# A change to a kernel

A Trainium2 kernel in raw Bass. Each change is traced through the code before it is run; then its result is given, and at the end why.

## The inputs

From the reference program:

~~~python
kernel_name = 'mk_conv_seq_d2_conv_nhwc256_r2_77eefb'
~~~

The reference program's inputs, by name, type and shape:

~~~text
x: float32 [2, 128, 128, 128]
L0_conv_n1_g: float32 [128]
L0_conv_n1_b: float32 [128]
L0_conv_n2_g: float32 [128]
L0_conv_n2_b: float32 [128]
L0_conv_w1: float32 [2, 8, 16, 16]
L0_conv_b1: float32 [2, 8, 16]
L0_conv_w2: float32 [2, 8, 16, 16]
L0_conv_b2: float32 [2, 8, 16]
L0_conv_mw1: float32 [128, 512]
L0_conv_mb1: float32 [512]
L0_conv_mw2: float32 [512, 128]
L0_conv_mb2: float32 [128]
L1_conv_n1_g: float32 [128]
L1_conv_n1_b: float32 [128]
L1_conv_n2_g: float32 [128]
L1_conv_n2_b: float32 [128]
L1_conv_w1: float32 [2, 8, 16, 16]
L1_conv_b1: float32 [2, 8, 16]
L1_conv_w2: float32 [2, 8, 16, 16]
L1_conv_b2: float32 [2, 8, 16]
L1_conv_mw1: float32 [128, 512]
L1_conv_mb1: float32 [512]
L1_conv_mw2: float32 [512, 128]
L1_conv_mb2: float32 [128]
~~~

## The kernel

This version passes the check below. Parts that the changes do not touch are left out, as marked.

~~~python
from contextlib import ExitStack
import numpy as np
import concourse.bass as bass
from concourse import mybir
F32 = mybir.dt.float32
F32R = mybir.dt.float32r
I32 = mybir.dt.int32
ALU = mybir.AluOpType
ACT = mybir.ActivationFunctionType
P = 128
IMAGES, LAYERS = 2, 2
# ... lines 12 to 18 stand in the diff
ROWS = 4
TILES = H // ROWS
TOK = ROWS * W
GROUP = 4
CGROUPS = C // GROUP
BATCHES = KWS // GROUP
UNITS = 2 * BATCHES + 2
# ... lines 26 to 30 left out
STEPS = [(layer, image) for layer in range(LAYERS) for image in range(IMAGES)]
LAG = 2
PAIRS = TILES // 2
RS = PAIRS + 1
Z_POOL = TILES - 2
BATCH = (2, 4, 4, 5, 5, 5, 4, 3)
# ... lines 37 to 41 left out
EVEN = KWS + 1
# ... lines 43 to 45 left out
SOON = 24
V_DVE = SOON // 2 + 2
V_ACT = CGROUPS - V_DVE
# ... lines 49 to 55 stand in the diff
HELD_BANK = (6, 7, 0, 2)
def row_of():
    h = np.arange(P)
    h[:HALF], h[HALF] = np.arange(1, HALF + 1), 0
    return h
def dft_constants():
    n = np.arange(P, dtype=np.float64)
    h = row_of().astype(np.float64)
    turn = 2 * np.pi / P
# ... lines 65 to 70 left out
    fh = np.concatenate([np.cos(turn * np.outer(h, k)), np.sin(turn * np.outer(h, k[1:-1]))], 1) * scale
    k_of = np.concatenate([k, -k[1:-1]])
    ih = np.concatenate([np.cos(turn * np.outer(k_of, h[:HALF + 1])),
                         np.sin(turn * np.outer(k_of, -h[HALF + 1:]))], 1) * scale
    de = 2 * np.stack([cos, -sin], 2)[:, :KWS]
    do = 2 * np.stack([-sin, -cos], 2)[:, :KWS]
# ... lines 77 to 86 stand in the diff
        self.eng, self.sem, self.base, self.trip, self.n = eng, sem, 0, None, 0
    def add(self, ins):
        ins.then_inc(self.sem, 1)
        self.n += 1
    def settle(self):
        at = self.base + self.n
        self.eng.wait_ge(self.sem, at if self.trip is None else self.trip * self.per + at)
    def enter(self, trip, per, first):
        self.base, self.n, self.trip, self.per = self.base + self.n - first * per, 0, trip, per
    def leave(self, end):
        assert self.n == self.per, self.n
        self.base, self.n, self.trip = self.base + end * self.per, 0, None
def afno(nc, x, consts, params, out):
    ctx = ExitStack()
    with ctx:
        top = [(nc.sbuf_base + 63) // 64 * 64]
        def at(name, shape, offset, dtype=F32):
            return nc.alloc_sbuf_tensor_at(name, shape, dtype, offset=offset)
        def size(shape):
            return int(np.prod(shape[1:])) * 4
        def sb(name, shape, dtype=F32):
            offset = top[0]
            top[0] = (offset + size(shape) + 31) // 32 * 32
            return at(name, shape, offset, dtype)
        def sem(name):
            return ctx.enter_context(nc.semaphore(name))
        work_at = top[0]
        first = sb("first", [P, H, C])
        work_end = top[0]
        arena_at = [0, 0]
        arena = [None, None]
        for i in range(2):
            arena_at[i] = top[0]
# ... lines 120 to 126 stand in the diff
        def spec_of(s):
            return spectra[(s + 1) % 2]
        def y_of(s):
            return columns_of[s % 2]
        def v_of(s):
            return paired[(s + 1) % 2]
        def resid_of(s):
            return arena[s % 2]
# ... lines 135 to 145 stand in the diff
        gain1 = sb("gain1", [P, C])
        columns = sb("columns", [P, 2 + CHUNKS])
        gain2, beta2, mb1 = columns[:, 0:1], columns[:, 1:2], columns[:, 2:]
        mb1f = sb("mb1f", [P, LAYERS, CHUNKS])
        stats = sb("stats", [P, 2, 4 * ROWS, 3])
        rstd = sb("rstd", [P, 2, 4 * ROWS])
# ... lines 152 to 156 left out
        mw1raw = at("mw1raw", [P, LATENT], xout_at + size([P, ROWS, C]))
        o = work_at
        gsb = at("gsb", [P, 2, GROUP, P], o); o += size(gsb.shape)
        usb = at("usb", [P, 2, GROUP, P], o); o += size(usb.shape)
# ... lines 161 to 167 stand in the diff
        o = work_at
        xnext = at("xnext", [P, 4, ROWS, C], o); o += size(xnext.shape)
        gz = at("gz", [P, 4, ROWS, C], o); o += size(gz.shape)
        hn = at("hn", [P, 2, ROWS, C], o); o += size(hn.shape)
        gel = at("gel", [P, 2, CHUNKS, TOK], o); o += size(gel.shape)
# ... lines 173 to 186 left out
        pva = at("pva", [P, PB * ROWS], o); o += size(pva.shape)
        pn0 = at("pn0", [P, PB * ROWS], o); o += size(pn0.shape)
        ps = ctx.enter_context(nc.psum_tensor("ps", [P, 8, 512], F32))
        between = nc.dram_tensor("between", [IMAGES, H, W, C], F32).ap()
        aside = nc.dram_tensor("aside", [IMAGES, TILES, W, ROWS, C], F32).ap()
# ... lines 192 to 197 stand in the diff
        s1_mm, a_act, a_dve = (sem(n) for n in ("s1_mm", "a_act", "a_dve"))
        s2_mm, m1_mm, m2_mm = sem("s2_mm"), sem("m1_mm"), sem("m2_mm")
        g_out, e_out, u_out, o_out, v_out, y_done = (
            sem(n) for n in ("g_out", "e_out", "u_out", "o_out", "v_out", "y_done"))
        t_edge, x_mm = sem("t_edge"), sem("x_mm")
        ih_mm, v_act, v_dve = sem("ih_mm"), sem("v_act"), sem("v_dve")
        mlp_w, mlp_b_mm, mlp_b = sem("mlp_w"), sem("mlp_b_mm"), sem("mlp_b")
        iw_mm, h2_done, rs_done = sem("iw_mm"), sem("h2_done"), sem("rs_done")
        iw_soon = sem("iw_soon")
        hn_done, t_mm, hi_out, lo_out = sem("hn_done"), sem("t_mm"), sem("hi_out"), sem("lo_out")
        f1_mm, gelu_out, f2_mm, x_out, mb2_done, z_new = (
            sem("f1_mm"), sem("gelu_out"), sem("f2_mm"), sem("x_out"), sem("mb2_done"), sem("z_new"))
        xn_in = [sem(f"xn_in{i}") for i in range(4)]
        x_st = [sem(f"x_st{i}") for i in range(2)]
        last_in, row0_in, row0_st = sem("last_in"), sem("row0_in"), sem("row0_st")
        early_st, late_st = sem("early_st"), sem("late_st")
        gz_st = [sem(f"gz_st{i}") for i in range(4)]
        resid_in = [sem(f"resid_in{i}") for i in range(3)]
        dve_own, pool_own = sem("dve_own"), sem("pool_own")
# ... lines 217 to 223 left out
        def transfers(sp, dram, tile, j, r, done, row0, store):
            last = isinstance(j, int) and 4 * j + r == TILES - 1
# ... lines 226 to 229 left out
            for far, near, signal in whole:
                sp.dma_start(far if store else near, near if store else far).then_inc(signal, 16)
        block = ctx.enter_context(nc.Block())
        def inverse_std(dve, chain, m2, v, y, t):
# ... lines 234 to 247 left out
            chain.add(dve.tensor_tensor(t, t, v, ALU.mult))
            chain.settle()
            chain.add(dve.scalar_tensor_tensor(y, t, 1.5, y, ALU.add, ALU.mult))
            chain.settle()
        def spectrum_of(n):
# ... lines 253 to 260 stand in the diff
        def zrow(s, h):
            return rows_of(s)[:, :, bass.ds(h, 1), :].rearrange("p t h e -> p t (h e)")
        RESID_IN = (16 * 4, 16 * 4, 16 * (TILES - 8))
        def by_row(tile):
            return tile.rearrange("p h (t e) -> p h t e", e=2)
        def ztile(s, h0):
            return rows_of(s)[:, :, bass.ds(h0, ROWS), :].rearrange("p t h e -> p h t e")
        def gains(g):
            return pairs(g).unsqueeze(1).to_broadcast([P, ROWS, C // 2, 2])
# ... lines 270 to 286 stand in the diff
                sp.dma_start(mw1raw[:, :], params[layer]["mw1"]).then_inc(raw_in, 16)
                sp.dma_start(columns[:, :], params[layer]["columns"]).then_inc(raw_in, 16)
            def load_mlp(layer):
                p = params[layer]
                sp.dma_start(mw2[:, layer], p["mw2"].rearrange("(m k) c -> k m c", m=CHUNKS)).then_inc(mlp_in, 16)
                sp.dma_start(mb2rep[:, :], p["mb2"].to_broadcast([P, C])).then_inc(mlp_in, 16)
            def load_first(b, a, n, h):
                sp.dma_start(first[:, a:a + n, :], rows(source[0], h, n)).then_inc(x_in[b], 16)
            at_row = [ROWS * sum(BATCH[:b]) for b in range(len(BATCH) + 1)]
            for b in range(len(BATCH)):
                lo, hi = at_row[b], at_row[b + 1]
                if lo <= HALF < hi:
                    load_first(b, lo, HALF - lo, lo + 1)
                    sp.dma_start(first[:, HALF, :], source[0][0]).then_inc(row0_in, 16)
                    load_first(b, HALF + 1, hi - HALF - 1, HALF + 1)
# ... lines 302 to 307 stand in the diff
            turns = sorted(range(TILES), key=lambda t: t if t < R_DVE else 2 * (t - R_DVE) + 1)
            for t in turns:
                if t < R_DVE:
                    sp.wait_ge(r_dve, t + 1)
                else:
                    sp.wait_ge(r_done, t - R_DVE + 1)
                sp.dma_start(aside[0, slot_of(t)], first[:, ROWS * t:ROWS * t + ROWS, :]).then_inc(
                    early_st if t < EARLY else late_st, 16)
            def put_aside(s, j, r):
                sp.wait_ge(r_done, R_POOL0 + TILES * s + 4 * j + r + 1)
                to = aside[(s + 1) % 2, bass.ds(4 * j + r, 1)].rearrange("t w h c -> w (t h) c")
                sp.dma_start(to, gz[:, r]).then_inc(gz_st[r], 16)
            for s, (layer, _) in enumerate(STEPS):
                last = s == len(STEPS) - 1
                if s:
                    for i in range(2):
                        sp.wait_ge(x_st[i], 16 * (TILES // 2 * s - i))
                    sp.wait_ge(row0_st, 16 * (s - 1))
                    for r in range(4):
                        sp.wait_ge(gz_st[r], 16 * (TILES // 4) * s)
                else:
                    sp.wait_ge(early_st, 16 * EARLY)
                    sp.wait_ge(late_st, 16 * (TILES - EARLY))
                if s % IMAGES == 0:
                    load_raw(layer)
                sp.wait_ge(y_done, (UNITS + 1) * (s + 1))
                if s % IMAGES == 0:
# ... lines 335 to 341 stand in the diff
                def load_last():
                    for r in (2, 3):
                        transfers(sp, source[s + 1], xlast[:, r - 2], TILES // 4 - 1, r, last_in, row0_in, False)
                def store(j, r):
                    sp.wait_ge(x_out, X_CREDIT + TILES * s + 4 * j + r + 1)
# ... lines 347 to 350 left out
                for n in range(TILES):
                    sp.wait_ge(ih_mm, CGROUPS * s + n + 1)
                    sp.dma_start(resid_of(s)[:, ROWS * n:ROWS * n + ROWS, :], aside[s % 2, n]).then_inc(
                        resid_in[min(n // 4, 2)], 16)
                if s:
                    sp.wait_ge(x_out, X_CREDIT + TILES * s)
# ... lines 357 to 379 left out
            for i in range(2):
                sp.wait_ge(x_st[i], 16 * (TILES // 2) * len(STEPS))
            sp.wait_ge(row0_st, 16 * len(STEPS))
        @block.tensor
# ... lines 384 to 394 stand in the diff
                    pe.wait_ge(a_act, cg + 1)
                elif cg % 2:
                    pe.wait_ge(a_dve, CGROUPS // 2 * (s - 1) + cg // 2 + 1)
                else:
                    pe.wait_ge(a_act, CGROUPS + CGROUPS // 2 * (s - 1) + cg // 2 + 1)
            def dft_w(s):
# ... lines 401 to 410 left out
                for cg in range(CGROUPS):
# ... lines 412 to 415 left out
                    for i in range(GROUP):
                        mm = pe.matmul(ps[:, 2 + cg % 4, P * i:P * i + P], rows_of(s)[:, (GROUP * cg + i) // 2, :, i % 2], FW,
                                       start=True, stop=True)
                    mm.then_inc(s1_mm, 1)
            def dft_h(s, n):
                g, q = spectrum_of(n), n % 2
                b = g // 2
                if g >= 2:
# ... lines 424 to 468 stand in the diff
                pe.wait_ge(x_out, X_CREDIT + TILES * s - (s > 0))
                dft_h(s, 0)
                for cg in (CGROUPS - 2, CGROUPS - 1):
                    evicted(s, cg)
# ... lines 473 to 496 stand in the diff
                mm.then_inc(x_mm, 1)
            def turned(s, cg):
                if cg > SOON + 3:
                    pe.wait_ge(v_act, V_ACT * s + cg // 2 + 1 + (cg - SOON - 3) // 2)
                elif cg % 2:
# ... lines 502 to 504 left out
            def first_pair(s, a, b):
# ... lines 506 to 512 left out
                for bank, m, h0 in ((6, DE, 0), (7, DO, H - ROWS)):
                    dst = ps[:, bank - (2 if a else 0), 0:ROWS * GROUP * (b - a)]
                    mm = pe.matmul(dst, m, v_of(s)[:, t, h0:h0 + ROWS, :], start=True, stop=True)
                mm.then_inc(iw_soon if a == 0 else iw_mm, 1)
            def idft_h(s):
                pe.wait_ge(y_done, (UNITS + 1) * (s + 1) - 1)
                for cg in range(CGROUPS):
                    if cg == CGROUPS // 2:
                        pe.wait_ge(y_done, (UNITS + 1) * (s + 1))
                    if cg >= 4:
                        turned(s, cg - 4)
                    for i in range(GROUP):
                        ch, q = place(GROUP * cg + i)
                        mm = pe.matmul(ps[:, cg % 4, P * i:P * i + P],
# ... lines 527 to 530 left out
            def mlp_bias(s):
                pe.wait_ge(raw_in, RAW_IN * (s // IMAGES + 1))
                for m in range(CHUNKS):
                    mm = pe.matmul(ps[:, 3, m:m + 1], mw1raw[:, P * m:P * m + P], beta2[:, 0:1],
                                   start=(m == 0), stop=(m == CHUNKS - 1), skip_group_check=True)
                mm.then_inc(mlp_b_mm, 1)
            def idft_w(s, p):
                pe.wait_ge(h2_done, TILES * s + 2 * p)
                even = v_of(s)[:, :, bass.ds(p * ROWS, ROWS), :]
                odd = v_of(s)[:, :, bass.ds(p * -ROWS + (H - ROWS), ROWS), :]
                pe.matmul(ps[:, 6], DE, even, start=True, stop=True)
                if isinstance(p, int) and p == PAIRS - 1:
                    dst = ps[:, 7].rearrange("p (t h e) -> p t h e", h=ROWS, e=2)
                    pe.matmul(dst[:, :, 1:], DO, odd[:, :, 1:], start=True, stop=True, skip_group_check=True)
                    mm = pe.matmul(dst[:, :, 0], DE, odd[:, :, 0], start=False, stop=True, skip_group_check=True)
                else:
                    mm = pe.matmul(ps[:, 7], DO, odd, start=True, stop=True)
                mm.then_inc(iw_mm, 1)
            def turn(s, n, r):
# ... lines 550 to 552 left out
                for i in range(ROWS):
                    mm = pe.transpose(ps[:, 4 + r % 2, P * i:P * i + P], hn[:, r % 2, i, :], IDENT)
                mm.then_inc(t_mm, 1)
            def products(layer, r, m, bank):
                h, l = mw1h[:, layer, P * m:P * m + P], mw1l[:, layer, P * m:P * m + P]
                pe.matmul(bank, h, hth[:, r % 2, :], start=True, stop=False)
                pe.matmul(bank, h, htl[:, r % 2, :], start=False, stop=False)
                pe.matmul(bank, l, hth[:, r % 2, :], start=False, stop=True).then_inc(f1_mm, 1)
# ... lines 561 to 567 stand in the diff
                    pe.wait_ge(gelu_out, CHUNKS * (TILES * s - 1) + m + 1)
                    for i in range(ROWS):
                        mm = pe.matmul(ps[:, HELD % 2, P * i:P * i + P], gel[:, HELD % 2, m, P * i:P * i + P],
                                       mw2[:, (s - 1) // IMAGES, m, :], start=(m == 0 and i == 0), stop=(m == CHUNKS - 1),
                                       skip_group_check=True)
                mm.then_inc(f2_mm, 1)
# ... lines 574 to 579 left out
            def fc2(s, n, r, m):
# ... lines 581 to 583 left out
                for i in range(ROWS):
                    mm = pe.matmul(ps[:, r % 2, P * i:P * i + P], gel[:, r % 2, m, P * i:P * i + P], mw2[:, s // IMAGES, m, :],
                                   start=(m == 0 and i == 0), stop=(m == CHUNKS - 1), skip_group_check=True)
                if m == CHUNKS - 1:
                    mm.then_inc(f2_mm, 1)
            def keep_warm(n, bank=2):
                for _ in range(n):
                    pe.matmul(ps[:, bank, 0:P], IDENT, FH, start=True, stop=True)
# ... lines 592 to 633 left out
            for s in range(len(STEPS)):
                if s % IMAGES == 0:
                    dc_bias(s // IMAGES)
                dft_w(s)
                filter_(s)
                idft_h(s)
# ... lines 640 to 653 stand in the diff
                act.wait_ge(m1_mm, UNITS * s + n + 1)
                src = ps[:, 2 + q].rearrange("p (j k) -> p j k", j=GROUP)
                act.copy(usb[:, q, 0:kws, 0:EVEN], src[:, 0:kws, 0:EVEN]).then_inc(e_out, 1)
            def o_relu(s, n, q, kws=GROUP, first=False):
                act.wait_ge(u_out, UNITS * s + n + 1)
                if not first:
                    act.wait_ge(m2_mm, UNITS * s + n - 1)
                dst = osb[:, q, 0:kws, :].rearrange("p j k -> p (j k)")
                src = usb[:, q, 0:kws, :].rearrange("p j k -> p (j k)")
                act.activation(dst, src, ACT.Relu, bias=b1v[:, q:q + 1]).then_inc(o_out, 1)
            def v_out_(s, cg, r):
                act.wait_ge(ih_mm, CGROUPS * s + cg + 1)
                evict_v(act.copy, s, cg, r).then_inc(v_act, 1)
            def normal(s, j, r, part):
# ... lines 668 to 672 left out
                for i in (2 * part, 2 * part + 1):
                    row = resid_of(s)[:, bass.ds(ROWS * n + i, 1), :].rearrange("p h c -> p (h c)")
                    ins = act.activation(hn[:, r % 2, i, :], row, ACT.Identity,
                                         bias=shift[:, r // 2, r % 2 * ROWS + i:r % 2 * ROWS + i + 1],
# ... lines 677 to 679 left out
            def hi(s, n, r):
                act.wait_ge(t_mm, TILES * s + n + 1)
                act.copy(hth[:, r % 2, :], ps[:, 4 + r % 2]).then_inc(hi_out, 1)
            def gelu(s, n, r, m):
# ... lines 684 to 686 left out
                act.activation(gel[:, r % 2, m, :], ps[:, 2 + m % 2], ACT.Gelu, bias=mb1f[:, s // IMAGES, m:m + 1]).then_inc(
                    gelu_out, 1)
            def gelu_held(s, m):
                act.wait_ge(f1_mm, CHUNKS * (TILES * s - 1) + m + 1)
                if m == 0:
                    act.wait_ge(f2_mm, TILES * s - 2)
# ... lines 693 to 706 stand in the diff
                    for i in range(ROWS):
                        h = t * ROWS + i
                        ins = act.activation(zrow(0, h), pairs(first[:, h, :]), ACT.Identity,
                                             bias=pnm[:, h:h + 1], scale=prs[:, h:h + 1])
                    ins.then_inc(z_act, 1)
            for s in range(len(STEPS)):
                if s:
# ... lines 714 to 722 stand in the diff
                else:
                    act.wait_ge(early_st, 16 * EARLY)
                for q in range(2):
# ... lines 726 to 745 stand in the diff
                batch(BATCHES - 1, last=True)
                if s:
                    gelu_held(s, 0)
                    gelu_held(s, 1)
                act.wait_ge(y_done, (UNITS + 1) * (s + 1))
# ... lines 751 to 788 left out
                    tile(TILES // 4 - 1, r)
        @block.vector
        def _(dve):
            own = Chain(dve, dve_own)
            def scale_spectral(n):
                dve.wait_ge(dc_mm, n + 1)
                own.add(dve.tensor_scalar(dcbias[:, :], ps[:, 7, 0:2], DC, None, ALU.mult))
                own.add(dve.tensor_scalar(betarow[0:1, :], betarow[0:1, :], DC, None, ALU.mult))
# ... lines 797 to 803 stand in the diff
                for i in range(ROWS - 2, -1, -2):
                    src = buf[:, bass.ds(row + i, 2), :].rearrange("p h c -> p c h")
                    ins = dve.bn_stats(to[:, i:i + 2, :].rearrange("p h k -> p (h k)"), src)
                return ins
            dve.nop().then_inc(x_out, X_CREDIT)
            def chain_step(b, k):
                n = ROWS * BATCH[b]
                own_rows = slice(ROWS * sum(BATCH[:b]), ROWS * sum(BATCH[:b]) + n)
# ... lines 812 to 832 left out
            for b in range(len(BATCH)):
# ... lines 834 to 837 left out
                for i in range(2 * BATCH[b]):
                    h = ROWS * t0 + 2 * i
                    src = first[:, h:h + 2, :].rearrange("p h c -> p c h")
# ... lines 841 to 850 left out
            for b in range(len(BATCH)):
                t0 = sum(BATCH[:b])
                for t in range(t0 + PRO_POOL[b], t0 + BATCH[b] - PRO_ACT[b]):
                    for i in range(ROWS):
                        h = ROWS * t + i
                        ins = dve.tensor_scalar(zrow(0, h), pairs(first[:, h, :]), pst[:, h, 1:2], prs[:, h:h + 1],
# ... lines 857 to 865 stand in the diff
                    own.add(dve.tensor_copy(ps[:, 7, C:2 * C], gain1[:, :]))
                    dve.wait_ge(z_dve, Z_DVE0)
# ... lines 868 to 876 left out
                dve.tensor_tensor(first[:, h, :], first[:, h, :], tmp, ALU.add).then_inc(r_dve, 1)
            def combine(s, n, q, kws=GROUP):
                dve.wait_ge(e_out, UNITS * s + n + 1)
                odd = ps[:, 2 + q].rearrange("p (j k) -> p j k", j=GROUP)[:, 0:kws, EVEN:]
                u = usb[:, q, 0:kws, :]
                ops = (ALU.add, ALU.subtract) if kws > 1 else (ALU.subtract, ALU.add)
# ... lines 883 to 894 stand in the diff
                if kws == 1 or isinstance(b, int) and b == 0:
                    edge = yedge[:, 0 if kws > 1 else 1, :, :, q].rearrange("p r c -> p c r")
                    ins = dve.tensor_tensor(edge, v[:, :, 0], cl[:, :, 0], ALU.subtract)
                    if kws == 1:
                        ins.then_inc(y_done, 1)
                        return
                    own.add(ins)
                    dst, v, cl = y_of(s)[:, q, :, 2:2 * GROUP], v[:, :, 1:], cl[:, :, 1:]
                else:
                    dst = y_of(s)[:, q, :, bass.ds(2 * GROUP * b, 2 * GROUP)]
                v, cl = (t.rearrange("p c j r -> p c (j r)") for t in (v, cl))
                dve.tensor_tensor(dst, v, cl, ALU.subtract).then_inc(y_done, 1)
            def edges(s):
                dve.wait_ge(y_done, (UNITS + 1) * s + 4)
# ... lines 909 to 916 left out
            def edges_out(s):
                dve.wait_ge(x_mm, s + 1)
                dst = y_of(s)[:, :, :, 0:2].rearrange("p q c r -> p r q c")
                src = ps[:, 6, 0:2 * C].rearrange("p (r c q) -> p r q c", r=2, q=2)
                for r in range(2):
                    ins = dve.tensor_scalar(dst[:, r], src[:, r], 0.5, None, ALU.mult)
                ins.then_inc(y_done, 1)
# ... lines 924 to 936 left out
            def first_sums(s, a, b):
                t = slice(GROUP // 2 * a, GROUP // 2 * b)
                top, low = (by_row(resid_of(s)[:, ROWS * e:ROWS * e + ROWS, :])[:, :, t] for e in range(2))
                even, odd = (ps[:, bank - (2 if a else 0), 0:ROWS * GROUP * (b - a)].rearrange(
# ... lines 941 to 997 left out
            for s in range(len(STEPS)):
                last = s == len(STEPS) - 1
# ... lines 1000 to 1002 left out
                if s == 0:
                    for t in range(R_DVE):
                        residual(t)
# ... lines 1006 to 1038 stand in the diff
                        v_out_(s, 4 * j + r, r)
                if s % IMAGES == 0:
                    split_weights(s)
# ... lines 1042 to 1049 left out
                def pair(i, h):
# ... lines 1051 to 1076 left out
                    if nxt:
                        for e in range(2):
                            dve.wait_ge(xn_in[2 * h + e], 16 * ((TILES // 4 - h) * s + i))
                            rows_ = slice((2 + e) * ROWS, (3 + e) * ROWS)
# ... lines 1081 to 1269 left out
    params = [{n: given(f"L{layer}_{n}", a) for n, a in laid_out(layer).items()} for layer in range(LAYERS)]
# ... lines 1271 to 1274 left out
~~~

## The check

Each version is built for the chip and then run in the instruction-level simulator with its race detector on. The run must end, and the outputs must be finite and agree with the reference within bounds. A version can fail by a data race, a semaphore race, a deadlock, NaN or inf, wrong values, a read of memory that it has not written, or a refusal by the build. The simulator fills memory that was never written with NaN and refuses most reads of bytes that still belong to an earlier tile. The race detector takes semaphore waits and drains, with what follows from them, as order. Queue order serves between TensorE's matmuls and transposes, except in the row-tile case below; on another engine it does not order a compute instruction's write after an earlier compute instruction's read, whatever the distance. It also counts as data races, when nothing orders them, two engines on one PSUM bank and 32-partition quadrant, reads included; two matmuls from different row tiles of one tiling mode into one bank and quadrant; and two Pool instructions in which different Q7 cores both read or both write the same 16 partitions, the cores being counted from each operand's start partition. A wait on an engine's compute instruction covers its earlier compute instructions. Most reads of SBUF or PSUM bytes last written under another tensor's name are refused, padding included.

## Change 1, to the kernel above

~~~diff
--- before.py
+++ after.py
@@ -12,7 +12,8 @@
 H = W = C = 128
 HALF = C // 2
 BLOCK = 16
-BLOCKS = HALF // BLOCK
+QUART = HALF // 2
+BLOCKS = QUART // BLOCK
 LATENT = 4 * C
 CHUNKS = LATENT // P
 KWS = W // 2
@@ -49,7 +50,9 @@
 R_POOL0 = TILES - R_DVE
 ROW0_BATCH = 4
 Z_DVE0 = TILES - sum(PRO_ACT) - sum(PRO_POOL)
-SPEC_IN = 16 * 6
+SPEC_IN, VEC_IN = 16 * 13, 16 * 5
+PAIRED = UNITS // 2
+EDGE_PAIR = 4
 RAW_IN = MLP_IN = 16 * 2
 X_CREDIT = 2
 HELD = TILES - 1
@@ -77,10 +80,10 @@
     for d in (de, do):
         d[:, 0, 0], d[:, 0, 1] = cos[:, 0], cos[:, KWS]
     reverse = (k_of[:, None] % P == -k_of[None] % P).astype(np.float64)
-    block = (np.arange(P) % HALF) // BLOCK
+    block = (np.arange(P) % QUART) // BLOCK
     mask = (block[:, None] == np.arange(BLOCKS)[None]).astype(np.float64)
     parts = [fw.reshape(P, P), fh, ih, de.reshape(P, P).T, do.reshape(P, P).T, np.eye(P), reverse]
-    sign = np.where(np.arange(P) < HALF, 1.0, -1.0)[:, None]
+    sign = np.where(np.arange(P) % HALF < QUART, 1.0, -1.0)[:, None]
     return np.concatenate([*parts, mask, sign * mask, -sign * mask], 1).astype(np.float32)
 class Chain:
     def __init__(self, eng, sem):
@@ -120,7 +123,7 @@
             arena[i] = sb(f"arena{i}", [P, H, C])
         flat = [a[:, :, :].rearrange("p h c -> p (h c)") for a in arena]
         paired = [a.rearrange("p (t h e) -> p t h e", h=H, e=2) for a in flat]
-        spectra = [a.rearrange("p (k a b d) -> p k a b d", a=2, b=2, d=HALF) for a in flat]
+        spectra = [a.rearrange("p (k a g b d) -> p k a g b d", a=2, g=2, b=2, d=QUART) for a in flat]
         columns_of = [a.rearrange("p (q c k) -> p q c k", q=2, c=HALF) for a in flat]
         def rows_of(s):
             return paired[s % 2]
@@ -135,11 +138,13 @@
         cst = sb("cst", [P, CONSTS])
         FW, FH, IH, DE, DO, IDENT, REVERSE = (cst[:, i * P:(i + 1) * P] for i in range(7))
         mask = cst[:, 7 * P:].rearrange("p (s b) -> p s b", s=3)
-        w1s = sb("w1s", [P, 2, 2, 2, HALF])
-        w2s = sb("w2s", [P, 2, 2, HALF])
+        w1s = sb("w1s", [P, 2, 2, 2, QUART])
+        w2s = sb("w2s", [P, 2, 2, QUART])
+        swapped = sb("swapped", [P, 2])
         wraw = sb("wraw", [P, 2, 2, 2, BLOCK])
         vectors = sb("vectors", [P, 4, 2])
-        gain64, beta64, b1v, dcbias = (vectors[:, i, :] for i in range(4))
+        b1v, dcbias = vectors[:, 2, :], vectors[:, 3, :]
+        gain64, beta64 = ((vectors[:, i, 0:1], swapped[:, i:i + 1]) for i in range(2))
         b2rep = sb("b2rep", [P, 2, 2, HALF])
         b2cols = sb("b2cols", [P, 2, HALF, 2])
         betarow = sb("betarow", [P, C])
@@ -161,7 +166,6 @@
         osb = at("osb", [P, 2, GROUP, P], o); o += size(osb.shape)
         vsb = at("vsb", [P, 2, HALF, GROUP, 2], o); o += size(vsb.shape)
         csb = at("csb", [P, 2, HALF, GROUP, 2], o); o += size(csb.shape)
-        nyq = at("nyq", [P, 2, P], o); o += size(nyq.shape)
         yedge = at("yedge", [P, 2, 2, HALF, 2], o); o += size(yedge.shape)
         tedge = at("tedge", [P, 2, 2, C], o); o += size(tedge.shape)
         assert o <= work_at + EARLY * size([P, ROWS, C])
@@ -192,6 +196,7 @@
         cst_in, mask_in = sem("cst_in"), sem("mask_in")
         x_in = [sem(f"x_in{b}") for b in range(len(BATCH))]
         spec_in, gain_in, raw_in, mlp_in = sem("spec_in"), sem("gain_in"), sem("raw_in"), sem("mlp_in")
+        vec_in = sem("vec_in")
         spec_built, dc_mm, spec_done = sem("spec_built"), sem("dc_mm"), sem("spec_done")
         st_pro, z_dve, z_act, z_pool, gz_done, r_done, r_dve = (
             sem(n) for n in ("st_pro", "z_dve", "z_act", "z_pool", "gz_done", "r_done", "r_dve"))
@@ -253,8 +258,8 @@
             return n if isinstance(n, int) and n < 2 else n - 2
         def place(c):
             return c % HALF, c // HALF
-        def evict_a(copy, s, q, cg, r):
-            dst = spec_of(s)[:, :, q, :, bass.ds(GROUP * cg, GROUP)]
+        def evict_a(copy, s, q, g, cg, r):
+            dst = spec_of(s)[:, :, q, g ^ q, :, bass.ds(GROUP * cg, GROUP)]
             return copy(dst, ps[:, 2 + r].rearrange("p (i k r) -> p k r i", i=GROUP, r=2))
         def pairs(row):
             return row.rearrange("p (t e) -> p t e", e=2)
@@ -270,17 +275,27 @@
         def evict_v(copy, s, cg, r):
             n = GROUP // 2
             return copy(v_of(s)[:, bass.ds(n * cg, n), :, :], ps[:, r].rearrange("p (t e h) -> p t h e", t=n, e=2))
+        def load_weights(eng, p):
+            for g in range(2):
+                for r in range(2):
+                    own_rows = slice(HALF * g + QUART * r, HALF * g + QUART * (r + 1))
+                    turn = slice(None, None, -1 if r else 1)
+                    for w, q0, q1, h in ((1, 0, 2, g), (0, 0, 1, g), (0, 1, 2, 1 - g)):
+                        given_rows = slice(QUART * h, QUART * (h + 1))
+                        eng.dma_start(wraw[own_rows, w, :, q0:q1], p["blocks"][given_rows, w, turn, q0:q1]).then_inc(
+                            spec_in, 16)
+            b2 = p["b2"].unsqueeze(0).to_broadcast([P, 2, 2, HALF])
+            eng.dma_start(b2rep[:, :, :, :], b2).then_inc(spec_in, 16)
         @block.sync
         def _(sp):
-            def load_spectral(layer):
+            def load_vectors(layer):
                 p = params[layer]
-                sp.dma_start(wraw[0:HALF], p["blocks"][0:HALF]).then_inc(spec_in, 16)
-                for j in range(2):
-                    sp.dma_start(wraw[HALF:, :, j], p["blocks"][HALF:, :, 1 - j]).then_inc(spec_in, 16)
-                sp.dma_start(vectors[:, 0:3, :], p["vectors"]).then_inc(spec_in, 16)
-                b2 = p["b2"].unsqueeze(0).to_broadcast([P, 2, 2, HALF])
-                sp.dma_start(b2rep[:, :, :, :], b2).then_inc(spec_in, 16)
-                sp.dma_start(betarow[0:1, :], p["n1_b"]).then_inc(spec_in, 16)
+                halves = p["vectors"].rearrange("(r g i) v q -> g r i v q", r=2, g=2)
+                for g in range(2):
+                    own_rows = slice(HALF * g, HALF * (g + 1))
+                    sp.dma_start(vectors[own_rows, 0:3, :], halves[g]).then_inc(vec_in, 16)
+                    sp.dma_start(swapped[own_rows, :], halves[1 - g][:, :, 0:2, 1]).then_inc(vec_in, 16)
+                sp.dma_start(betarow[0:1, :], p["n1_b"]).then_inc(vec_in, 16)
             def load_gain(layer):
                 sp.dma_start(gain1[:, :], params[layer]["n1_g"].to_broadcast([P, C])).then_inc(gain_in, 16)
             def load_raw(layer):
@@ -302,6 +317,7 @@
                 else:
                     load_first(b, lo, hi - lo, lo + (lo < HALF))
             sp.dma_start(cst[:, :CONSTS - MASKS], consts[:, :CONSTS - MASKS]).then_inc(cst_in, 16)
+            load_vectors(0)
             load_gain(0)
             def slot_of(t):
                 return 2 * t if t < TILES // 2 else 2 * (TILES - 1 - t) + 1
@@ -335,7 +351,8 @@
                     load_mlp(layer)
                 if not last and STEPS[s + 1][0] != layer:
                     load_gain(layer + 1)
-                    load_spectral(layer + 1)
+                    load_weights(sp, params[layer + 1])
+                    load_vectors(layer + 1)
                 def load(j, r):
                     sp.wait_ge(r_done, R_POOL0 + TILES * s + 4 * j + r - 3)
                     transfers(sp, source[s + 1], xnext[:, r], j, r, xn_in[r], row0_in, False)
@@ -384,11 +401,14 @@
         def _(pe):
             def dc_bias(n):
                 pe.wait_ge(spec_built, n + 1)
+                pe.wait_ge(vec_in, VEC_IN * (n + 1))
                 if n:
                     pe.wait_ge(h2_done, TILES * IMAGES * n)
                 for q in range(2):
-                    mm = pe.matmul(ps[:, 7, q:q + 1], w1s[0:HALF, 0, q].rearrange("p r c -> p (r c)"),
-                                   beta64[0:HALF, q:q + 1], start=(q == 0), stop=True, skip_group_check=True)
+                    for g in range(2):
+                        rows_, cols = slice(HALF * g, HALF * g + QUART), slice(HALF * (g ^ q), HALF * (g ^ q) + HALF)
+                        mm = pe.matmul(ps[cols, 7, q:q + 1], w1s[rows_, 0, q].rearrange("p r c -> p (r c)"),
+                                       beta64[q][rows_], start=(q == 0), stop=True, skip_group_check=True)
                 mm.then_inc(dc_mm, 1)
             def evicted(s, cg):
                 if s == 0:
@@ -424,45 +444,53 @@
                     pe.wait_ge(g_out, 2 * BATCHES * s + g - 1)
                 for i in range(GROUP):
                     mm = pe.matmul(ps[:, q, P * i:P * i + P],
-                                   spec_of(s)[:, GROUP * b + i, q].rearrange("p r c -> p (r c)"), FH,
+                                   spec_of(s)[:, GROUP * b + i, q].rearrange("p g r c -> p (g r c)"), FH,
                                    start=True, stop=True)
                 mm.then_inc(s2_mm, 1)
-            def mix1(s, n):
-                g, q = spectrum_of(n), n % 2
-                alone = n in (2, 3)
+            def mix1(s, p):
+                alone = p == 1
                 if not alone:
-                    pe.wait_ge(g_out, 2 * BATCHES * s + g + 1)
-                if n >= 2:
-                    pe.wait_ge(u_out, UNITS * s + n - 1)
-                def both(dst, src, w_even, w_odd, start):
-                    pe.matmul(dst[:, :, 0:EVEN], w_even, src[:, :, 0:EVEN], start=start, stop=True,
-                              skip_group_check=True)
-                    return pe.matmul(dst[:, :, EVEN:], w_odd, src[:, :, EVEN:], start=False, stop=True,
-                                     skip_group_check=True)
-                even, odd = (w1s[:, i, q].rearrange("p r c -> p (r c)") for i in range(2))
+                    pe.wait_ge(g_out, 2 * BATCHES * s + spectrum_of(2 * p + 1) + 1)
+                if p:
+                    pe.wait_ge(u_out, UNITS * s + 2 * p)
+                def quarters(j0, j1, depth, k0, k1, kind, start):
+                    for q in range(2):
+                        for g in range(2):
+                            own_rows = slice(HALF * g + depth[0], HALF * g + depth[1])
+                            cols = slice(HALF * (g ^ q), HALF * (g ^ q) + HALF)
+                            dst = ps[cols, 2 + q].rearrange("p (j k) -> p j k", j=GROUP)[:, 0:j1 - j0] if alone else \
+                                ps[cols, 2 + q].rearrange("p (j k) -> p j k", j=GROUP)[:, j0:j1]
+                            mm = pe.matmul(dst[:, :, k0:k1], w1s[own_rows, kind, q].rearrange("p r c -> p (r c)"),
+                                           gsb[own_rows, q, j0:j1, k0:k1], start=start, stop=True, skip_group_check=True)
+                    return mm
                 if alone:
-                    dst = ps[:, 2 + q, 0:P].rearrange("p (j k) -> p j k", j=1)
-                    mm = both(dst, nyq[HALF:P, q].rearrange("p (j k) -> p j k", j=1), odd[HALF:P], even[HALF:P], True)
-                else:
-                    dst = ps[:, 2 + q].rearrange("p (j k) -> p j k", j=GROUP)
-                    src = gsb[:, q]
-                    if g >= 2:
-                        mm = both(dst, src, even, odd, True)
-                    else:
-                        both(dst[:, 1:], src[:, 1:], even, odd, True)
-                        both(dst[:, 0:1], src[0:HALF, 0:1], even[0:HALF], odd[0:HALF], False)
+                    quarters(0, 1, (QUART, HALF), 0, EVEN, 1, True)
+                    mm = quarters(0, 1, (QUART, HALF), EVEN, P, 0, False)
+                elif p:
+                    quarters(0, GROUP, (0, HALF), 0, EVEN, 0, True)
+                    mm = quarters(0, GROUP, (0, HALF), EVEN, P, 1, False)
+                else:
+                    quarters(1, GROUP, (0, HALF), 0, EVEN, 0, True)
+                    quarters(1, GROUP, (0, HALF), EVEN, P, 1, False)
+                    quarters(0, 1, (0, QUART), 0, EVEN, 0, False)
+                    quarters(0, 1, (0, QUART), EVEN, P, 1, False)
+                    for q in range(2):
                         mm = pe.matmul(ps[:, 2 + q, 0:1], IDENT, dcbias[:, q:q + 1], start=False, stop=True,
                                        skip_group_check=True)
-                mm.then_inc(m1_mm, 1)
-            def mix2(s, n):
-                q, kws = n % 2, 1 if n in (2, 3) else GROUP
-                pe.wait_ge(o_out, UNITS * s + n + 1)
-                if n >= 2:
-                    pe.wait_ge(v_out, UNITS * s + n - 1)
-                for i in range(kws):
-                    mm = pe.matmul(ps[:, 4 + q, P * i:P * i + P], osb[:, q, i, :],
-                                   w2s[:, q].rearrange("p r c -> p (r c)"), start=True, stop=True)
-                mm.then_inc(m2_mm, 1)
+                mm.then_inc(m1_mm, 2)
+            def mix2(s, p):
+                kws = 1 if p == 1 else GROUP
+                if p >= 2:
+                    pe.wait_ge(v_out, UNITS * s + 2 * p - 2)
+                for q in range(2):
+                    pe.wait_ge(o_out, UNITS * s + 2 * p + q + 1)
+                    for i in range(kws):
+                        for g in range(2):
+                            own_rows = slice(HALF * g, HALF * (g + 1))
+                            at_ = 2 * HALF * 2 * q + HALF * i
+                            mm = pe.matmul(ps[:, 4 + 2 * (p % 2) + g, at_:at_ + HALF], osb[own_rows, q, i, :],
+                                           w2s[own_rows, q].rearrange("p r c -> p (r c)"), start=True, stop=True)
+                mm.then_inc(m2_mm, 2)
             def filter_(s):
                 for cg in (CGROUPS // 2 - 2, CGROUPS // 2 - 1):
                     evicted(s, cg)
@@ -473,24 +501,28 @@
                 dft_h(s, 1)
                 pe.wait_ge(spec_done, 1 + s // IMAGES)
                 mix1(s, 0)
-                soon = 4
-                for n in range(UNITS):
-                    if n + 1 < UNITS:
-                        mix1(s, n + 1)
-                    if soon < UNITS and (n == 0 or n >= 2):
-                        dft_h(s, soon)
-                        soon += 1
-                    if n == UNITS - 2 and not s:
-                        keep_warm(2, 6)
-                    if n == UNITS - 1 and not s:
-                        keep_warm(7, 6)
-                    if n >= UNITS - 2 and s:
-                        fc1_held(s, n - UNITS + 2)
-                    mix2(s, n)
-                    if n == 5:
+                for q in range(2):
+                    dft_h(s, 4 + q)
+                for p in range(PAIRED):
+                    if p + 1 < PAIRED:
+                        mix1(s, p + 1)
+                    if p == EDGE_PAIR + 1:
+                        pe.wait_ge(y_done, (UNITS + 1) * s + 2 * EDGE_PAIR + 2)
+                    mix2(s, p)
+                    if p == EDGE_PAIR:
                         edges(s)
+                    if p and p + 2 < PAIRED:
+                        for q in range(2):
+                            dft_h(s, 2 * p + 4 + q)
+                if s:
+                    fc1_held(s, 0)
+                    fc1_held(s, 1)
+                else:
+                    pe.wait_ge(v_out, UNITS * s + UNITS - 2)
+                    keep_warm(8, 6)
             def edges(s):
                 pe.wait_ge(t_edge, s + 1)
+                pe.wait_ge(v_out, UNITS * s + 2 * EDGE_PAIR)
                 for i, m in enumerate((REVERSE, IDENT)):
                     mm = pe.matmul(ps[:, 6, 0:2 * C], m, tedge[:, i].rearrange("p k c -> p (k c)"),
                                    start=(i == 0), stop=(i == 1))
@@ -561,7 +593,7 @@
             def fc1_held(s, m):
                 if m == 0:
                     pe.wait_ge(lo_out, TILES * s)
-                    pe.wait_ge(y_done, (UNITS + 1) * s + 7)
+                    pe.wait_ge(v_out, UNITS * s + UNITS - 2)
                 products((s - 1) // IMAGES, HELD, m, ps[:, HELD_BANK[m]])
             def fc2_held(s):
                 for m in range(CHUNKS):
@@ -640,14 +672,12 @@
                 mlp(s)
         @block.scalar
         def _(act):
-            def a_out(s, q, j, r):
-                act.wait_ge(s1_mm, CGROUPS * s + CGROUPS // 2 * q + 4 * j + r + 1)
-                evict_a(act.copy, s, q, 4 * j + r, r).then_inc(a_act, 1)
+            def a_out(s, q, g, j, r):
+                act.wait_ge(s1_mm, CGROUPS * s + CGROUPS // 2 * q + CGROUPS // 4 * g + 4 * j + r + 1)
+                evict_a(act.copy, s, q, g, 4 * j + r, r).then_inc(a_act, 1)
             def g_copy(s, n, q, first=False):
                 act.wait_ge(s2_mm, 2 * BATCHES * s + spectrum_of(n) + 1)
-                if first:
-                    act.copy(nyq[HALF:P, q], ps[HALF:P, q, 0:P])
-                else:
+                if not first:
                     act.wait_ge(m1_mm, UNITS * s + n - 1)
                 act.copy(gsb[:, q].rearrange("p j k -> p (j k)"), ps[:, q]).then_inc(g_out, 1)
             def e_copy(s, n, q, kws=GROUP):
@@ -693,14 +723,7 @@
                 act.activation(gel[:, HELD % 2, m, :], ps[:, HELD_BANK[m]], ACT.Gelu,
                                bias=mb1f[:, (s - 1) // IMAGES, m:m + 1]).then_inc(gelu_out, 1)
             act.dma_start(cst[:, CONSTS - MASKS:], consts[:, CONSTS - MASKS:]).then_inc(mask_in, 16)
-            p = params[0]
-            act.dma_start(wraw[0:HALF], p["blocks"][0:HALF]).then_inc(spec_in, 16)
-            for j in range(2):
-                act.dma_start(wraw[HALF:, :, j], p["blocks"][HALF:, :, 1 - j]).then_inc(spec_in, 16)
-            act.dma_start(vectors[:, 0:3, :], p["vectors"]).then_inc(spec_in, 16)
-            b2 = p["b2"].unsqueeze(0).to_broadcast([P, 2, 2, HALF])
-            act.dma_start(b2rep[:, :, :, :], b2).then_inc(spec_in, 16)
-            act.dma_start(betarow[0:1, :], p["n1_b"]).then_inc(spec_in, 16)
+            load_weights(act, params[0])
             for b in range(len(BATCH)):
                 act.wait_ge(st_pro, b + 1)
                 for t in range(sum(BATCH[:b + 1]) - PRO_ACT[b], sum(BATCH[:b + 1])):
@@ -714,9 +737,10 @@
                     act.wait_ge(x_out, X_CREDIT + TILES * s - 1)
                     act.wait_ge(mb2_done, TILES * s)
                 for q in range(2):
-                    with act.Fori(0, CGROUPS // 8) as j:
-                        for r in ((0, 2) if s else range(4)):
-                            a_out(s, q, j, r)
+                    for g in range(2):
+                        with act.Fori(0, CGROUPS // 16) as j:
+                            for r in ((0, 2) if s else range(4)):
+                                a_out(s, q, g, j, r)
                 if s:
                     for r in range(4):
                         act.wait_ge(gz_st[r], 16 * (TILES // 4) * s)
@@ -726,20 +750,22 @@
                     g_copy(s, q, q, first=True)
                 for q in range(2):
                     e_copy(s, q, q)
+                for q in range(2):
                     o_relu(s, q, q, first=True)
                 for q in range(2):
                     e_copy(s, 2 + q, q, kws=1)
-                    o_relu(s, 2 + q, q, kws=1)
-                    if q == 0:
-                        g_copy(s, 4, 0)
+                o_relu(s, 2, 0, kws=1)
+                for q in range(2):
+                    g_copy(s, 4 + q, q)
+                o_relu(s, 3, 1, kws=1)
                 def batch(b, last=False):
                     n = 2 * b + 2
-                    g_copy(s, n + 1, 1)
-                    e_copy(s, n, 0)
+                    for q in range(2):
+                        e_copy(s, n + q, q)
                     o_relu(s, n, 0)
                     if not last:
-                        g_copy(s, n + 2, 0)
-                    e_copy(s, n + 1, 1)
+                        for q in range(2):
+                            g_copy(s, n + 2 + q, q)
                     o_relu(s, n + 1, 1)
                 with act.Fori(1, BATCHES - 1) as b:
                     batch(b)
@@ -797,7 +823,7 @@
                 for q in range(2):
                     for kind in range(2):
                         t = w1s[:, kind, q].rearrange("p r c -> p (r c)")
-                        own.add(dve.tensor_scalar(t, t, gain64[:, q:q + 1], None, ALU.mult))
+                        own.add(dve.tensor_scalar(t, t, gain64[q], None, ALU.mult))
                 own.settle()
                 dve.nop().then_inc(spec_done, 1)
             def bn(buf, row, to):
@@ -857,9 +883,9 @@
                                                 ALU.subtract, ALU.mult)
                     ins.then_inc(z_dve, 1)
             scale_spectral(0)
-            def a_out(s, q, j, r):
-                dve.wait_ge(s1_mm, CGROUPS * s + CGROUPS // 2 * q + 4 * j + r + 1)
-                evict_a(dve.tensor_copy, s, q, 4 * j + r, r).then_inc(a_dve, 1)
+            def a_out(s, q, g, j, r):
+                dve.wait_ge(s1_mm, CGROUPS * s + CGROUPS // 2 * q + CGROUPS // 4 * g + 4 * j + r + 1)
+                evict_a(dve.tensor_copy, s, q, g, 4 * j + r, r).then_inc(a_dve, 1)
             def residual(t):
                 if t == 0:
                     dve.wait_ge(gain_in, 16)
@@ -883,12 +909,14 @@
                 dve.tensor_tensor(u[:, :, EVEN:], u[:, :, 1:KWS], odd, ops[1])
                 ins = dve.tensor_tensor(u[:, :, 1:KWS], u[:, :, 1:KWS], odd, ops[0])
                 ins.then_inc(u_out, 1)
-            def shrink(s, n, b, q, kws=GROUP):
+            def shrink(s, n, b, q, odd, kws=GROUP):
                 dve.wait_ge(m2_mm, UNITS * s + n + 1)
-                bias = b2cols[:, q].unsqueeze(2).to_broadcast([P, HALF, kws, 2])
                 v, cl = vsb[:, q, :, 0:kws], csb[:, q, :, 0:kws]
-                src = ps[:, 4 + q, 0:P * kws].rearrange("p (j r c) -> p c j r", j=kws, r=2)
-                dve.tensor_tensor(v, src, bias, ALU.add).then_inc(v_out, 1)
+                bias = b2cols[:, q].rearrange("p (g i) r -> p g i r", g=2).unsqueeze(3).to_broadcast([P, 2, QUART, kws, 2])
+                at_ = GROUP * HALF * q
+                src = ps[:, 4 + 2 * odd:6 + 2 * odd, at_:at_ + HALF * kws].rearrange(
+                    "p g (j r i) -> p g i j r", j=kws, r=2)
+                dve.tensor_tensor(v.rearrange("p (g i) j r -> p g i j r", g=2), src, bias, ALU.add).then_inc(v_out, 1)
                 dve.wait_ge(v_out, UNITS * s + n + 1)
                 own.add(dve.tensor_scalar(cl, v, -LAM, LAM, ALU.max, ALU.min))
                 own.settle()
@@ -1006,33 +1034,37 @@
                     dve.wait_ge(r_done, R_POOL0)
                 else:
                     for q in range(2):
-                        with dve.Fori(0, CGROUPS // 8) as j:
-                            for r in (1, 3):
-                                a_out(s, q, j, r)
+                        for g in range(2):
+                            with dve.Fori(0, CGROUPS // 16) as j:
+                                for r in (1, 3):
+                                    a_out(s, q, g, j, r)
                         if q == 0 and s % IMAGES == 0:
                             scale_spectral(s // IMAGES)
                 combine(s, 0, 0)
                 combine(s, 1, 1)
-                shrink(s, 0, 0, 0)
-                combine(s, 2, 0, kws=1)
-                shrink(s, 1, 0, 1)
-                combine(s, 3, 1, kws=1)
-                shrink(s, 2, BATCHES, 0, kws=1)
-                combine(s, 4, 0)
-                shrink(s, 3, BATCHES, 1, kws=1)
+                for q in range(2):
+                    combine(s, 2 + q, q, kws=1)
+                    shrink(s, q, 0, q, 0)
+                for q in range(2):
+                    combine(s, 4 + q, q)
+                    shrink(s, 2 + q, BATCHES, q, 1, kws=1)
                 edges(s)
-                def batch(b, last=False):
+                def batch(b, odd, last=False):
                     for q in range(2):
-                        if not (last and q):
-                            combine(s, 2 * b + 3 + q, 1 - q)
-                        shrink(s, 2 * b + 2 + q, b, q)
-                batch(1)
-                edges_out(s)
-                with dve.Fori(2, BATCHES - 1) as b:
-                    own.enter(b, 2, 2)
-                    batch(b)
-                own.leave(BATCHES - 1)
-                batch(BATCHES - 1, last=True)
+                        if not last:
+                            combine(s, 2 * b + 4 + q, q)
+                        shrink(s, 2 * b + 2 + q, b, q, odd)
+                        if isinstance(b, int) and b + 1 == EDGE_PAIR and q == 0:
+                            edges_out(s)
+                for b in range(1, EDGE_PAIR):
+                    batch(b, (b + 1) % 2)
+                with dve.Fori(EDGE_PAIR // 2, BATCHES // 2 - 1) as i:
+                    own.enter(i, 4, EDGE_PAIR // 2)
+                    for h in range(2):
+                        batch(2 * i + h, 1 - h)
+                own.leave(BATCHES // 2 - 1)
+                batch(BATCHES - 2, 1)
+                batch(BATCHES - 1, 0, last=True)
                 dve.wait_ge(y_done, (UNITS + 1) * (s + 1))
                 with dve.Fori(0, SOON // 4) as j:
                     for r in (1, 3):
~~~

### Trace

1. The diff in order.
- QUART = 32, so BLOCKS = 2. SPEC_IN becomes 208 and VEC_IN is 80. PAIRED and EDGE_PAIR are new.
- `dft_constants`: mask and sign go by quarters of 32 rows.
- `spectra` gains an axis g. w1s and w2s halve in the free dimension, `swapped` is new, nyq goes.
- `evict_a` writes slot `g ^ q`.
- `load_weights` and `load_vectors` replace `load_spectral`, with the new semaphore vec_in.
- PE: `dc_bias` (bank 7), `mix1` by pairs (banks 2, 3), `mix2` (banks 4 to 7), `filter_`, `edges` (bank 6), and the `fc1_held` wait.
- ACT: nested eviction loops, g_copy without nyq, new order of copies and relus.
- DVE: gain operand, `shrink` source banks, new batch order.

2. DMA counts. `load_weights` has 2 × 2 × 3 = 12 block transfers plus b2, so 13 × 16 = 208, which is SPEC_IN. `load_vectors` has 2 × 2 + 1 = 5, so 80, which is VEC_IN. For r = 1 the block source is stepped by -1 on a DRAM axis of size 2, and the innermost BLOCK axis stays contiguous. `halves[g]` is (r, i, v, q) = [2, 32, 3, 2] against an SBUF view of [64, 3, 2]. The element counts match at 384, with 64 rows in the same order. Whether the builder demands equal ranks is not printed, so this remains a small doubt.

3. Are the vectors present when read? `dc_bias` waits `vec_in` at 80(n+1) before reading `beta64[q]`. The DVE waits `dc_mm` before `gain64[q]`, so it inherits that wait. ACT reads b1v after u_out, downstream of mix1(0), which waits spec_done. Each first read is covered.

4. Row tiles in `mix1`. With depth (0, 64), g = 0 uses rows 0–63 and g = 1 uses rows 64–127. For q = 0 both go to bank 2: g = 0 at partitions 0–63, g = 1 at 64–127. For q = 1, bank 3: g = 0 at 64–127, g = 1 at 0–63. Each bank and quadrant therefore sees one row tile. The (0, QUART) products start at 0 or 64 and keep that mapping. The (QUART, HALF) products of p = 1 start at 32 or 96, in the same banks, after `pe.wait_ge(u_out, UNITS * s + 2)`. That count needs combine(0) and combine(1), which follow the ACT copies, which follow m1_mm of p = 0. The change of row tile is bridged by a wait.

5. Flags in mix1(0). The first call, j = 1..3 with start=True, clears bank 2 + q over two quadrants per g, and both halves are covered. The j = 0 products find clear bits and overwrite, then IDENT × dcbias adds in column 0. The accumulation is right.

6. `mix2`. g selects bank 4 + 2(p % 2) + g, so row tile 0 and row tile 64 never meet in a bank. At p = 0, g = 0 fills bank 4, with q = 0 at columns 0–255 and q = 1 at 256–511. Each product is 64 wide at HALF·i, matching `shrink`'s `at_ = GROUP * HALF * q`. Before p = 2, `v_out` 2 says both units of p = 0 were read. Within p = 0, could `shrink(0)` on DVE read bank 4 while q = 1 is written there? `m2_mm` rises by 2 only after the last product, so no.

7. `dc_bias` gets the same treatment. There is no wait inside the loops. The products are:
- q = 0, g = 0: rows 0–31, `cols` 0–63, bank 7 column 0.
- q = 0, g = 1: rows 64–95, cols 64–127, bank 7 column 0.
- q = 1, g = 0: rows 0–31, cols 64–127, bank 7 column 1.
- q = 1, g = 1: rows 64–95, cols 0–63, bank 7 column 1.

Here the bank is the constant 7 for both q, unlike `2 + q` in mix1. All four are K = 32, M = 64, so one tiling mode. The third product comes from row tile 0 into quadrants 2 and 3 of bank 7, which the second wrote from row tile 64. The fourth and first meet likewise in quadrants 0 and 1. Does queue order close it? The check says queue order does not serve across row tiles. The Trainium skill's PSUM page says two TensorE writes from different row tiles of one mode into one bank and quadrant raise the collision, disjoint columns being no protection, and small widths giving silently wrong sums. The old code used rows 0–63 for both q, a single row tile. This one stays open.

8. Are the values of `dc_bias` otherwise right? start=(q == 0) clears both column halves, and q = 1 overwrites column 1 on clear bits. Arithmetic is no concern beyond the collision.

9. Progress of the pipeline. mix1(1) needs u_out 2; mix2(0) needs o_out 2; ACT then does e_out 3, 4. g_copy(4) and g_copy(5) need m1_mm 3 and 4, met by mix1(1)'s total of 4. mix1(2) needs g_out 4 and u_out 4; DVE's combine(3) follows shrink(0), which needs m2_mm 1, given by mix2(0). At the edge, mix2(4) precedes `edges`, which waits v_out 8, that is units 0 to 7. DVE's shrink(8) gives y_done 9 and edges_out makes 10, which is what p = 5 waits for: 2·4 + 2. No cycle appears.

10. Bank 6 between edges and mix2. mix2(3) used banks 6 and 7, v_out 8 frees them, and mix2(5) waits y_done 10 after edges_out read bank 6. Ordered.

11. Weighing. The unordered pair in `dc_bias` lies on every schedule, is reached in the prologue before mix1, and has no wait between its members. The rank mismatch in the vector transfers is a lesser possibility of a refusal. The forecast is a data race on PSUM bank 7 between the q = 0 and q = 1 products.

Verdict before the run: it fails with a data race (chance of passing: 12 in 100).

### Result

The version was refused by the build.

~~~text
ValueError: Your last dimension for in_L0_vectors_dram ap.ap=[[384, 2], [6, 32], [2, 2]] isn't contiguous! This results in O(n) DMAs for 1 element each. Fix or silence with `dma_start(..., allow_slow_non_contiguous=True)` or `with nc.allow_non_contiguous_dma(reason=...)`, which add [1, 1] padding
  line 1304, in kernel: afno(nc, x, consts, params, out)
  line 289, in afno: @block.sync
  line 320, in _: load_vectors(0)
  line 297, in load_vectors: sp.dma_start(swapped[own_rows, :], halves[1 - g][:, :, 0:2, 1]).then_inc(vec_in, 16)
~~~

## Why change 1 failed

Another version passed the same check. Against the failing version (the hunks that bear on the fault; 3 others are left out):

~~~diff
--- before.py
+++ after.py
@@ -140,11 +140,11 @@
         mask = cst[:, 7 * P:].rearrange("p (s b) -> p s b", s=3)
         w1s = sb("w1s", [P, 2, 2, 2, QUART])
         w2s = sb("w2s", [P, 2, 2, QUART])
-        swapped = sb("swapped", [P, 2])
+        swapped = sb("swapped", [P, 3, 2])
         wraw = sb("wraw", [P, 2, 2, 2, BLOCK])
         vectors = sb("vectors", [P, 4, 2])
         b1v, dcbias = vectors[:, 2, :], vectors[:, 3, :]
-        gain64, beta64 = ((vectors[:, i, 0:1], swapped[:, i:i + 1]) for i in range(2))
+        gain64, beta64 = ((vectors[:, i, 0:1], swapped[:, i, 1:2]) for i in range(2))
         b2rep = sb("b2rep", [P, 2, 2, HALF])
         b2cols = sb("b2cols", [P, 2, HALF, 2])
         betarow = sb("betarow", [P, C])
@@ -294,7 +294,7 @@
                 for g in range(2):
                     own_rows = slice(HALF * g, HALF * (g + 1))
                     sp.dma_start(vectors[own_rows, 0:3, :], halves[g]).then_inc(vec_in, 16)
-                    sp.dma_start(swapped[own_rows, :], halves[1 - g][:, :, 0:2, 1]).then_inc(vec_in, 16)
+                    sp.dma_start(swapped[own_rows, :, :], halves[1 - g]).then_inc(vec_in, 16)
                 sp.dma_start(betarow[0:1, :], p["n1_b"]).then_inc(vec_in, 16)
             def load_gain(layer):
                 sp.dma_start(gain1[:, :], params[layer]["n1_g"].to_broadcast([P, C])).then_inc(gain_in, 16)
~~~

The build refuses `sp.dma_start(swapped[own_rows, :], halves[1 - g][:, :, 0:2, 1])`, reached through `load_vectors(0)`. `p["vectors"]` has rows of 3 × 2 = 6 elements, laid out (v, q). Fixing q at 1 drops the innermost axis, and `0:2` on v then becomes the last dimension with step 2. This is the message's `[[384, 2], [6, 32], [2, 2]]`: r steps 64 rows (384 elements), i steps 6, v steps 2. No run of neighbouring elements is left, so each of the 2 × 32 × 2 = 128 elements would need its own transfer.

The rule comes from the message: in a raw Bass `dma_start` like this one, a last dimension that is not contiguous is refused unless it is explicitly allowed. The DMA page of the Trainium skill gives the cost behind it: a strided last dim lowers to one descriptor per element.

The repair loads whole rows with `sp.dma_start(swapped[own_rows, :, :], halves[1 - g])`, whose last axis q has step 1. It widens the tile to `sb("swapped", [P, 3, 2])` and picks the q = 1 column on chip with `swapped[:, i, 1:2]`. That cures the pattern itself, and no allowance flag is used. The count of transfers stays 5, so `VEC_IN` still holds.

On a chip. The build refuses this version, so no program exists and nothing reaches a chip.

The trace in hindsight. Step 2 went wrong. It counted the five transfers of `load_vectors` and checked shapes only for `halves[g]` into `vectors`, then left a doubt about equal ranks. The passing version keeps that rank-4 source against a rank-3 view, so the doubt was unfounded. The sibling `halves[1 - g][:, :, 0:2, 1]` was counted but its steps were never formed. The trailing integer index 1 on the axis of size 2, over `rearrange("(r g i) v q -> g r i v q", r=2, g=2)`, shows a last step of 2. Step 2 did make the contiguity check for the block source and skipped it here.

Step 7's second fault, `dc_bias` writing bank 7 from row tiles 0 and 64 with no wait between, agrees with the printed code and the stated check, but no run reached it (not run). The passing version does not have it. Step 11 also ranked it wrongly: a refusal by the build comes before any race, so the transfers deserved the first look.

To carry over. When a change adds a DMA that picks one index of the innermost DRAM axis, write out the [step, count] pairs of the source and see whether the last step is still 1. Do this for every new transfer before weighing faults that only a run can meet.
